# A change to a kernel

A Trainium2 kernel in raw Bass. Each change is traced through the code before it is run; then its result is given, and at the end why.

## The inputs

From the reference program:

~~~python
kernel_name = 'mk_adaln_d1_jaxref_r4_47b42b'
~~~

The reference program's inputs, by name, type and shape:

~~~text
L0_attn_input_: float32 [4, 512, 512]
L0_attn_in_proj_w: float32 [3136, 512]
L0_attn_conv1d_weight: float32 [2048, 1, 4]
L0_attn_conv1d_bias: float32 [2048]
L0_attn_z_bias: float32 [1024]
L0_attn_D: float32 [64]
L0_attn_out_proj_w: float32 [512, 1024]
L0_ffn_weight: float32 [512, 512]
L0_ffn_bias: float32 [512]
L0_c: float32 [4, 512]
L0_wmod: float32 [512, 3072]
~~~

## The kernel

This version passes the check below. Parts that the changes do not touch are left out, as marked.

~~~python
from contextlib import ExitStack
import concourse.bass as bass
from concourse import mybir
F32 = mybir.dt.float32
F32R = mybir.dt.float32r
ALU = mybir.AluOpType
ACT = mybir.ActivationFunctionType
P = 128
NB, L, D = 4, 512, 512
DI, NG, NS, NH = 1024, 8, 64, 64
HD = DI // NH
HG = NH // NG
KC = D // P
Q = 128
NC = L // Q
GP = NG // 2
NT = 6
KS = 4
BIG = 16384.0
DT_MAX = 87.0
EPS = 1e-5
# ... lines 22 to 38 left out
def wait(eng, sem, count):
    if not isinstance(count, int) or count > 0:
        eng.wait_ge(sem, count)
class Shared:
    pass
def adaln_kernel(nc, x, w_in, conv_w, conv_b, z_bias, d_skip, w_out, w_ffn, b_ffn, cond, w_mod, out):
    with ExitStack() as ctx:
        s = Shared()
        def sb(name, shape, dt=F32):
            return ctx.enter_context(nc.sbuf_tensor(name, shape, dt))
        s.bank = [ctx.enter_context(nc.psum_tensor(f"bank{i}", [P, 512], F32)) for i in range(8)]
        s.ident = sb("ident", [P, P])
        s.tri = sb("tri", [P, P])
        s.mod_t = sb("mod_t", [P, 4, KC, NB])
        s.y_d = nc.dram_tensor("y_scratch", (NG * P, NB * L), F32).ap()
        s.ea_d = nc.dram_tensor("ea_scratch", (NB * NH, L), F32).ap()
        s.dd_d = nc.dram_tensor("dd_scratch", (NB * NH, L), F32).ap()
        s.a_d = nc.dram_tensor("a_scratch", (2, NB * NH, L), F32).ap()
        s.na_d = nc.dram_tensor("na_scratch", (2, NB * NH, L), F32).ap()
        s.cd_d = nc.dram_tensor("cd_scratch", (NH, NB * NC), F32).ap()
        s.g_d = nc.dram_tensor("gate_scratch", (2, NB, D), F32).ap()
        with ExitStack() as main_ctx:
            def sbm(name, shape, dt=F32):
                return main_ctx.enter_context(nc.sbuf_tensor(name, shape, dt))
            s.h_hi = sbm("h_hi", [P, NB, KC, L], F32R)
            s.h_lo = sbm("h_lo", [P, NB, KC, L], F32R)
            s.w_hi = sbm("w_hi", [P, NT, KC, P], F32R)
            s.w_lo = sbm("w_lo", [P, NT, KC, P], F32R)
            s.R = sbm("R", [R_ALL, 2, 2, HG * Q], F32R)
            s.Lm = sbm("Lm", [R_ALL, 2, 2, Q], F32R)
            s.wend = sbm("wend", [P, GP, NB, NC, 2 * HG])
            s.gpc = sbm("gpc", [P, GP, 4 * (KS + 1) + 2])
            prologue(nc, s, x, w_in, conv_w, conv_b, z_bias, d_skip, cond, w_mod)
            main_part(nc, s, w_in)
        tail_part(nc, s, x, w_out, w_ffn, b_ffn, out)
def tile_rows(gp, t):
    if t < 2:
        return (2 * gp + t) * P
    if t < 4:
        return gp * P + (DI if t == 2 else DI + NG * NS)
    return (2 * gp + t - 4) * P + DI + 2 * NG * NS
def prologue(nc, s, x, w_in, conv_w, conv_b, z_bias, d_skip, cond, w_mod):
    with ExitStack() as ctx:
        def sb(name, shape, dt=F32):
# ... lines 83 to 106 stand in the diff
        sc_ready, sct_pe, sct_ready = sem("sc_ready"), sem("sct_pe"), sem("sct_ready")
# ... lines 108 to 237 stand in the diff
                dve.bn_stats(st[:, i % 2, :], xt[:, i % 4, :]).then_inc(ln_bn, 1)
                dve.wait_ge(ln_bn, i + 1)
                if i >= 2:
                    dve.wait_ge(ln_rs, i - 1)
                    dve.wait_ge(ln_n, i - 1)
                dve.bn_aggr(mv[:, i % 2, :], st[:, i % 2, :]).then_inc(ln_st, 1)
            def normalize(i):
                dve.wait_ge(ln_rs, i + 1)
                if i >= 2:
# ... lines 247 to 328 stand in the diff
            dve.tensor_scalar(rabs[:, 1, :], rabs[:, 1, :], 0.25, None, ALU.max).then_inc(gate_v, 1)
# ... lines 330 to 460 stand in the diff
    with ExitStack() as ctx:
        def sb(name, shape, dt=F32):
            return ctx.enter_context(nc.sbuf_tensor("m_" + name, shape, dt))
        def sem(name):
            return ctx.enter_context(nc.semaphore("m_" + name))
        wraw = sb("wraw", [P, 2, D])
        wst = sb("wst", [P, 2, 2 * P])
        gcs = sb("gcs", [P, 22])
        cd = sb("cd", [P, GP, HG, NB * NC])
        cv, th = sb("cv", [P, 2, L]), sb("th", [P, 2, L])
        xs, gate = sb("xs", [P, 2, 2, L]), sb("gate", [P, 2, 2, L])
        Bt = sb("Bt", [P, 2, L])
        Ct = sb("Ct", [P, 2, 2, L])
        ea, dd = sb("ea", [P, 2, 2, L]), sb("dd", [P, 2, 2, L])
        E, M = sb("E", [P, 4, 4 * Q]), sb("M", [P, 4, 4 * Q])
        Gm = sb("Gm", [P, 2, Q])
        Xp = sb("Xp", [P, 2, 2 * HG, 32])
        Xw = sb("Xw", [P, 2, HG * HD])
        BTs = sb("BTs", [P, P])
        S, S1 = sb("S", [P, HG * HD]), sb("S1", [P, HG * HD])
        y1 = sb("y1", [P, 2, 2, L])
        t1 = sb("t1", [P, 2, L])
        A, DB, YB, GB, SB = s.bank[0:2], s.bank[2:4], s.bank[4:6], s.bank[6], s.bank[7]
        cd_ready, zeroed, gcs_ready = sem("cd_ready"), sem("zeroed"), sem("gcs_ready")
        rl_ready, eb_ready, wraw_ready = ([sem(f"{n}{i}") for i in range(2)] for n in ("rl_ready", "eb_ready", "wraw_ready"))
        in_done, lin_done, tap_done, conv_done, tanh_done, silu_done = (
            sem(n) for n in ("in_done", "lin_done", "tap_done", "conv_done", "tanh_done", "silu_done"))
        d_done, exp_done, prep_done, gm_done, m_done, yd_done = (
            sem(n) for n in ("d_done", "exp_done", "prep_done", "gm_done", "m_done", "yd_done"))
        bt_done, bt_read, xp_done, xw_done, st_done, s_part, s_new, yo_done = (
            sem(n) for n in ("bt_done", "bt_read", "xp_done", "xw_done", "st_done", "s_part", "s_new", "yo_done"))
        yo_scaled, y1_done, t1_done, t2_done, y_out, y_stored = (
            sem(n) for n in ("yo_scaled", "y1_done", "t1_done", "t2_done", "y_out", "y_stored"))
        w_pe, w_copied, w_hi_done, w_lo_done = sem("w_pe"), sem("w_copied"), sem("w_hi_done"), sem("w_lo_done")
        block = ctx.enter_context(nc.Block())
        def run(eng, step):
            for b in range(4):
# ... lines 498 to 512 left out
        def _(sp):
            a_v = s.a_d.rearrange("r (b g q h) t -> r b g q h t", b=NB, g=GP, q=2)
# ... lines 515 to 519 left out
            def load_decays(st, c):
                for h in range(HG):
                    sp.dma_start(s.R[R_POS + h:R_ALL:HG, c % 2, :, h * Q:(h + 1) * Q].bitcast(F32),
                                 a_v[:, st.b, st.gp, :, h, tok(c)]).then_inc(rl_ready[c % 2], 16)
# ... lines 524 to 532 left out
            def load_weights(gp, t):
                for_pair = w_rows(gp, t)
                sp.dma_start(wraw[:, t % 2, :], for_pair).then_inc(wraw_ready[t % 2], 16)
# ... lines 536 to 574 left out
        def _(pe):
# ... lines 576 to 589 left out
            def decays(st, c, sl):
                q, hh = sl // 2, sl % 2
                if sl == 0:
                    pe.wait_ge(rl_ready[c % 2], st.n(2 * 160, (c // 2 + 1) * 160))
                wait(pe, exp_done, st.n(16, 4 * c + sl - 1))
                pe.matmul(DB[sl % 2][:, :], s.Lm[:, c % 2, q, :], s.R[:, c % 2, q, hh * 512:(hh + 1) * 512],
                          start=True, stop=True).then_inc(d_done, 1)
# ... lines 597 to 607 left out
            def weights(gp, n):
                t, hh = n // 2, n % 2
# ... lines 610 to 670 left out
        def _(act):
            def linear(st, t):
# ... lines 673 to 676 left out
                scale, bias = (gcs[:, o + KS - 1:o + KS], gcs[:, o + KS:o + KS + 1]) if t < 4 else (1.0, gcs[:, 16 + t:17 + t])
# ... lines 678 to 842 left out
        def _(pool):
# ... lines 844 to 864 left out
            def split(gp, n):
                w = slice(2 * (n % 2), 2 * (n % 2) + 2)
                src = wst[:, n % 2, :].rearrange("p (k r) -> p k r", k=2)
                pool.wait_ge(w_copied, gp * 12 + n + 1)
                pool.tensor_tensor(s.w_lo[:, n // 2, w, :], src, s.w_hi[:, n // 2, w, :].bitcast(F32),
                                   ALU.subtract).then_inc(w_lo_done, 1)
# ... lines 871 to 891 left out
def tail_part(nc, s, x, w_out, w_ffn, b_ffn, out):
    with ExitStack() as ctx:
        def sb(name, shape, dt=F32):
            return ctx.enter_context(nc.sbuf_tensor("t_" + name, shape, dt))
        def sem(name):
            return ctx.enter_context(nc.semaphore("t_" + name))
# ... lines 898 to 903 left out
        half, eps = sb("half", [P, 1]), sb("eps", [P, 1])
        wo_raw, wf_raw = sb("wo_raw", [P, 2, DI]), sb("wf_raw", [P, 2, D])
        alpha, bias = sb("alpha", [P, D]), sb("bias", [P, D])
# ... lines 907 to 910 left out
        xt, x2 = sb("xt", [P, TT, D]), sb("x2", [P, TT, D])
        att, xn = sb("att", [P, 2, D]), sb("xn", [P, 2, D])
        st_, mv, rstd = sb("st", [P, 2, 6]), sb("mv", [P, 2, 2]), sb("rstd", [P, 2, 2])
        hf = sb("hf", [P, 2, KC, P])
        h_hi, h_lo = sb("h_hi", [P, 2, KC, P], F32R), sb("h_lo", [P, 2, KC, P], F32R)
        f1, o = sb("f1", [P, 2, D]), sb("o", [P, 2, D])
        OB, TB, FB, WB = s.bank[0:2], s.bank[2:4], s.bank[4:6], s.bank[6:8]
        d_wo, d_wf, d_y, d_x, d_out = (
            [sem(f"{n}{i}") for i in range(m)] for n, m in (("d_wo", 2), ("d_wf", 2), ("d_y", 4), ("d_x", 4), ("d_out", 2)))
        d_g, konst = sem("d_g"), sem("konst")
        w_pe, w_act, w_dve, sg_half = sem("w_pe"), sem("w_act"), sem("w_dve"), sem("sg_half")
# ... lines 922 to 986 left out
            def split(st):
                act.wait_ge(d_y[st.b], st.gp * 16 + 16)
                wait(act, op_done, st.n(1, -1))
                act.activation(y_hi[:, st.b % 2, :, :], yt[:, st.b, :, :], ACT.Copy).then_inc(yhi_done, 1)
# ... lines 991 to 1018 left out
            def split(st):
                pool.wait_ge(yhi_done, st.n(1, 1))
                pool.tensor_tensor(y_lo[:, st.b % 2, :, :], yt[:, st.b, :, :], y_hi[:, st.b % 2, :, :].bitcast(F32),
                                   ALU.subtract).then_inc(ylo_done, 1)
# ... lines 1023 to 1060 left out
            def normalize(st):
                dve.wait_ge(rs_done, st.n(1, 1))
                wait(dve, tr_done, st.n(1, -1))
                dve.tensor_scalar(xn[:, st.b % 2, :], x2[:, st.b, :], mv[:, st.b % 2, 0:1], rstd[:, st.b % 2, 1:2],
                                  ALU.subtract, ALU.mult).then_inc(xn_done, 1)
            def split(st):
                dve.wait_ge(hf_done, st.n(1, 1))
                wait(dve, ffn_done, st.n(1, -1))
                dve.tensor_copy(h_hi[:, st.b % 2, :, :], hf[:, st.b % 2, :, :]).then_inc(hhi_done, 1)
                dve.wait_ge(hhi_done, st.n(1, 1))
                dve.tensor_tensor(h_lo[:, st.b % 2, :, :], hf[:, st.b % 2, :, :], h_hi[:, st.b % 2, :, :].bitcast(F32),
                                  ALU.subtract).then_inc(hlo_done, 1)
# ... lines 1073 to 1121 left out
            def turn(st):
                i = st.b % 2
                pe.wait_ge(xn_done, st.n(1, 1))
                wait(pe, hf_done, st.n(1, -1))
                for k in range(KC):
                    ins = pe.transpose(TB[i][:, k * P:(k + 1) * P], xn[:, i, k * P:(k + 1) * P], s.ident[:, :])
                ins.then_inc(tr_done, 1)
# ... lines 1129 to 1188 left out
~~~

## The check

Each version is built for the chip and then run in the instruction-level simulator with its race detector on. The run must end, and the outputs must be finite and agree with the reference within bounds. A version can fail by a data race, a semaphore race, a deadlock, NaN or inf, wrong values, a read of memory that it has not written, or a refusal by the build. The simulator fills memory that was never written with NaN and refuses most reads of bytes that still belong to an earlier tile.

## Change 1, to the kernel above

~~~diff
--- before.py
+++ after.py
@@ -83,24 +83,23 @@
             return ctx.enter_context(nc.sbuf_tensor("p_" + name, shape, dt))
         def sem(name):
             return ctx.enter_context(nc.semaphore("p_" + name))
-        c4, th4, sc4 = sb("c4", [NB, D]), sb("th4", [NB, D]), sb("sc4", [NB, D])
         scT = sb("scT", [P, KC, NB])
         wm = sb("wm", [P, 2, KC, D])
         xt, xn = sb("xt", [P, 4, D]), sb("xn", [P, 2, D])
         st, mv, rstd = sb("st", [P, 2, 6]), sb("mv", [P, 2, 2]), sb("rstd", [P, 2, 2])
-        half = sb("half", [P, 1])
+        half, minus_one = sb("half", [P, 1]), sb("minus_one", [P, 1])
         hf = sb("hf", [P, 2, L])
         stage = sb("stage", [R_ALL, HG * Q])
         lstage = sb("lstage", [R_ALL, Q])
-        wa_raw = sb("wa_raw", [NH, D])
         wa_hi, wa_lo = sb("wa_hi", [P, KC, 192], F32R), sb("wa_lo", [P, KC, 192], F32R)
-        wraw = sb("wraw", [P, 2, D])
+        wraw, wst = sb("wraw", [P, 2, D]), sb("wst", [P, 2, 2 * P])
         rows, rabs, rsg = sb("rows", [NB, 2, D]), sb("rabs", [NB, 2, D]), sb("rsg", [NB, 2, D])
+        c4, th4, sc4 = rsg[:, 0, :], rabs[:, 0, :], rabs[:, 1, :]
         chunk_on = sb("chunk_on", [P, L])
-        dcol = sb("dcol", [P, 1])
-        r, e, den, sv, tt, pl, dt, tmp = [sb(f"a{i}", [P, L]) for i in range(8)]
-        ahi = sb("ahi", [P, L], F32R)
-        cde = sb("cde", [P, NC])
+        dcol, dhalf = sb("dcol", [P, 1]), sb("dhalf", [P, 1])
+        R_, E_, DEN, SV, TT_, PL, DT, TMP = [sb(f"a{i}", [P, 2, L]) for i in range(8)]
+        cde = sb("cde", [P, 2, NC])
+        wa_raw = TMP[0:NH, 0, :]
         d_c, d_wa, d_small, d_scr, d_gate = sem("d_c"), sem("d_wa"), sem("d_small"), sem("d_scr"), sem("d_gate")
         d_x, d_wm, d_w = [sem(f"d_x{i}") for i in range(4)], [sem(f"d_wm{i}") for i in range(2)], [sem(f"d_w{i}") for i in range(2)]
         konst, kcopy = sem("konst"), sem("kcopy")
@@ -108,130 +107,165 @@
         th_ready, mod_pe, mod_ready = sem("th_ready"), sem("mod_pe"), sem("mod_ready")
         gate_abs, gate_v, gate_ready = sem("gate_abs"), sem("gate_v"), sem("gate_ready")
         ln_bn, ln_st, ln_eps, ln_rs, ln_n = sem("ln_bn"), sem("ln_st"), sem("ln_eps"), sem("ln_rs"), sem("ln_n")
-        t_pe, h_act, h_hi, h_lo = sem("t_pe"), sem("h_act"), sem("h_hi"), sem("h_lo")
-        wa_pe, wa_act, wa_dve = sem("wa_pe"), sem("wa_act"), sem("wa_dve")
-        wt_pe, w_act, w_dve = sem("wt_pe"), sem("w_act"), sem("w_dve")
-        a_pe, a_act, a_v, we_pe, we_ev = sem("a_pe"), sem("a_act"), sem("a_v"), sem("we_pe"), sem("we_ev")
-        N_SMALL = 2 * 16 + GP + 2
-        A_DD, A_SUM, A_PARTS, A_END, A_EA, A_ALL = 23, 25, 29, 30, 31, 31
+        t_pe, h_hi, h_act = sem("t_pe"), sem("h_hi"), sem("h_act")
+        h_lo = [sem("h_lo_pool"), sem("h_lo_dve")]
+        wa_pe, wa_act, wa_dve, dh_ready = sem("wa_pe"), sem("wa_act"), sem("wa_dve"), sem("dh_ready")
+        wt_pe, w_act, w_pool = sem("wt_pe"), sem("w_act"), sem("w_pool")
+        a_pe, a_act, a_v, a_pool, we_pe, we_ev = sem("a_pe"), sem("a_act"), sem("a_v"), sem("a_pool"), sem("we_pe"), sem("we_ev")
+        N_SMALL = 10 + 2
+        A_DT, A_SUM, A_END, A_DD, A_LO, A_ALL = 14, 16, 17, 18, 19, 19
+        B_ABS, B_EXP, B_HI, B_EA, B_CD, B_WE, B_NEG, B_ALL = 1, 2, 3, 4, 5, 6, 7, 7
         SEC = [1, 0, 4, 3, 2, 5]
-        MOD_BANK = [6, 7, 0, 1]
+        MOD, DTB, GATE, WB, WE = (s.bank[6], s.bank[2]), s.bank[0:2], s.bank[3:5], s.bank[5:7], (s.bank[7], s.bank[0])
         block = ctx.enter_context(nc.Block())
         @block.sync
         def _(sp):
-            sp.dma_start(c4[:, :], cond).then_inc(d_c, 16)
             wmv = w_mod.rearrange("(k p) n -> p k n", p=P)
             xv = x.rearrange("b (t p) d -> (b t) p d", p=P)
-            sp.dma_start(xt[:, 0, :], xv[0]).then_inc(d_x[0], 16)
-            for n in range(2):
-                sp.dma_start(wm[:, n, :, :], wmv[:, :, SEC[n] * D:(SEC[n] + 1) * D]).then_inc(d_wm[n], 16)
-            for i in range(1, 4):
-                sp.dma_start(xt[:, i, :], xv[i]).then_inc(d_x[i], 16)
-            sp.dma_start(wa_raw[:, :], w_in[2 * DI + 2 * NG * NS:, :]).then_inc(d_wa, 16)
+            def load_x(i):
+                if i >= 4:
+                    sp.wait_ge(ln_n, i - 3)
+                sp.dma_start(xt[:, i % 4, :], xv[i]).then_inc(d_x[i % 4], 16)
+            def load_section(n):
+                if n >= 2:
+                    sp.wait_ge(mod_pe, n - 1)
+                sp.dma_start(wm[:, n % 2, :, :], wmv[:, :, SEC[n] * D:(SEC[n] + 1) * D]).then_inc(d_wm[n % 2], 16)
+            def load_weights(t):
+                if t >= 2:
+                    sp.wait_ge(wt_pe, 2 * (t - 2) + 2)
+                sp.dma_start(wraw[:, t % 2, :], w_in[tile_rows(0, t):tile_rows(0, t) + P, :]).then_inc(d_w[t % 2], 16)
+            sp.dma_start(c4, cond).then_inc(d_c, 16)
+            load_section(0)
+            load_x(0)
+            load_x(1)
+            load_section(1)
+            load_x(2)
+            load_x(3)
+            sp.dma_start(wa_raw, w_in[2 * DI + 2 * NG * NS:, :]).then_inc(d_wa, 16)
             for i in range(4, 16):
-                sp.wait_ge(ln_n, i - 3)
-                sp.dma_start(xt[:, i % 4, :], xv[i]).then_inc(d_x[i % 4], 16)
-            for n in range(2, 4):
-                sp.wait_ge(mod_pe, n - 1)
-                sp.dma_start(wm[:, n % 2, :, :], wmv[:, :, SEC[n] * D:(SEC[n] + 1) * D]).then_inc(d_wm[n % 2], 16)
-            for t in range(2):
-                sp.dma_start(wraw[:, t, :], w_in[tile_rows(0, t):tile_rows(0, t) + P, :]).then_inc(d_w[t], 16)
+                load_x(i)
+            load_section(2)
+            load_section(3)
+            for t in range(NT):
+                load_weights(t)
+            load_section(4)
+            load_section(5)
             for pb in range(2):
                 rows2 = slice(pb * P, pb * P + P)
-                n0 = A_ALL * pb
-                sp.wait_ge(a_v, n0 + A_DD)
-                sp.dma_start(s.dd_d[rows2, :], den[:, :]).then_inc(d_scr, 16)
-                sp.wait_ge(a_v, n0 + A_PARTS)
-                sp.dma_start(s.a_d[0, rows2, :], ahi[:, :].bitcast(F32)).then_inc(d_scr, 16)
-                sp.dma_start(s.a_d[1, rows2, :], sv[:, :]).then_inc(d_scr, 16)
-                sp.dma_start(s.na_d[0, rows2, :], r[:, :]).then_inc(d_scr, 16)
-                sp.dma_start(s.na_d[1, rows2, :], dt[:, :]).then_inc(d_scr, 16)
-                sp.wait_ge(a_v, n0 + A_EA)
-                sp.dma_start(s.ea_d[rows2, :], tt[:, :]).then_inc(d_scr, 16)
-                sp.wait_ge(a_act, 5 * pb + 5)
+                sp.wait_ge(a_v, A_ALL * pb + A_DD)
+                sp.dma_start(s.dd_d[rows2, :], DEN[:, pb, :]).then_inc(d_scr, 16)
+                sp.wait_ge(a_v, A_ALL * pb + A_LO)
+                sp.dma_start(s.a_d[0, rows2, :], E_[:, pb, :]).then_inc(d_scr, 16)
+                sp.dma_start(s.a_d[1, rows2, :], SV[:, pb, :]).then_inc(d_scr, 16)
+                sp.wait_ge(a_act, B_ALL * pb + B_NEG)
+                sp.dma_start(s.na_d[0, rows2, :], R_[:, pb, :]).then_inc(d_scr, 16)
+                sp.wait_ge(a_pool, 4 * pb + 4)
+                sp.dma_start(s.na_d[1, rows2, :], DT[:, pb, :]).then_inc(d_scr, 16)
+                sp.dma_start(s.ea_d[rows2, :], TT_[:, pb, :]).then_inc(d_scr, 16)
                 for q in range(2):
                     b = 2 * pb + q
                     with nc.allow_non_contiguous_dma(reason="a few decays per head"):
-                        sp.dma_start(s.cd_d[:, b * NC:(b + 1) * NC], cde[64 * q:64 * q + 64, :]).then_inc(d_scr, 16)
-            for n in range(4, 6):
-                sp.wait_ge(mod_pe, n - 1)
-                sp.dma_start(wm[:, n % 2, :, :], wmv[:, :, SEC[n] * D:(SEC[n] + 1) * D]).then_inc(d_wm[n % 2], 16)
-            for t in range(2, NT):
-                sp.wait_ge(wt_pe, 2 * (t - 2) + 2)
-                sp.dma_start(wraw[:, t % 2, :], w_in[tile_rows(0, t):tile_rows(0, t) + P, :]).then_inc(d_w[t % 2], 16)
+                        sp.dma_start(s.cd_d[:, b * NC:(b + 1) * NC], cde[64 * q:64 * q + 64, pb, :]).then_inc(d_scr, 16)
             sp.wait_ge(gate_ready, 2)
             sp.dma_start(s.g_d.rearrange("g b d -> b g d"), rows[:, :, :]).then_inc(d_gate, 16)
             sp.wait_ge(d_scr, 16 * 16)
             sp.wait_ge(d_gate, 16)
         @block.gpsimd
         def _(pool):
+            pool.memset(half[:, :], -0.5)
+            pool.memset(minus_one[:, :], -1.0).then_inc(konst, 1)
+            pool.wait_ge(konst, 1)
             pool.memset(s.ident[:, :], 0.0).then_inc(konst, 1)
-            pool.wait_ge(konst, 1)
-            pool.memset(s.tri[:, :], 0.125).then_inc(konst, 1)
             pool.wait_ge(konst, 2)
-            pool.memset(stage[:, :], 0.0).then_inc(konst, 1)
-            pool.wait_ge(konst, 3)
-            pool.memset(lstage[0:64, :], 0.0).then_inc(konst, 1)
-            pool.wait_ge(konst, 4)
-            pool.memset(lstage[64:96, :], 1.0).then_inc(konst, 1)
-            pool.wait_ge(konst, 5)
-            pool.memset(half[:, :], -0.5).then_inc(konst, 1)
-            pool.wait_ge(konst, 6)
-            pool.memset(chunk_on[:, :], 1.0).then_inc(konst, 1)
-            pool.wait_ge(konst, 7)
             pool.affine_select(out=s.ident[:, :], in_=s.ident[:, :], compare_op=ALU.not_equal, fill=1.0,
                                base=0, pattern=[[-1, P]], channel_multiplier=1).then_inc(konst, 1)
-            pool.wait_ge(konst, 8)
-            pool.affine_select(out=s.tri[:, :], in_=s.tri[:, :], compare_op=ALU.is_ge, fill=0.0,
-                               base=0, pattern=[[1, P]], channel_multiplier=-1).then_inc(konst, 1)
-            mrow = stage[0:64, :].rearrange("p (h s) -> p h s", h=HG)
-            pool.wait_ge(konst, 9)
-            pool.affine_select(out=mrow, in_=mrow, compare_op=ALU.is_ge, fill=-BIG,
-                               base=0, pattern=[[0, HG], [1, Q]], channel_multiplier=-2).then_inc(konst, 1)
-            lrow = lstage[0:64, :].rearrange("p (z r) -> p z r", r=2)
-            pool.wait_ge(konst, 10)
-            pool.affine_select(out=lrow, in_=lrow, compare_op=ALU.not_equal, fill=1.0,
-                               base=0, pattern=[[-1, Q // 2], [0, 2]], channel_multiplier=1).then_inc(konst, 1)
-            drow = stage[64:80, :].rearrange("p (h s) -> p h s", h=HG)
-            pool.wait_ge(konst, 11)
-            pool.affine_select(out=drow, in_=drow, compare_op=ALU.not_equal, fill=1.0,
-                               base=0, pattern=[[-1, HG], [0, Q]], channel_multiplier=1).then_inc(konst, 1)
-            pool.wait_ge(konst, 12)
-            pool.affine_select(out=drow, in_=drow, compare_op=ALU.not_equal, fill=1.0,
-                               base=-HG, pattern=[[-1, HG], [0, Q]], channel_multiplier=1).then_inc(konst, 1)
-            cmv = chunk_on[:, :].rearrange("p (c q) -> p c q", q=Q)
-            pool.wait_ge(konst, 13)
-            pool.affine_select(out=cmv, in_=cmv, compare_op=ALU.not_equal, fill=0.0,
-                               base=0, pattern=[[0, NC], [1, Q]], channel_multiplier=0).then_inc(konst, 1)
-            pool.wait_ge(konst, 14)
+            pool.wait_ge(konst, 3)
             pool.memset(wa_hi[:, :, :].bitcast(F32), 0.0).then_inc(konst, 1)
-            pool.wait_ge(konst, 15)
+            pool.wait_ge(konst, 4)
             pool.memset(wa_lo[:, :, :].bitcast(F32), 0.0).then_inc(konst, 1)
-            for i in range(16):
-                pool.wait_ge(ln_st, i + 1)
-                if i >= 2:
-                    pool.wait_ge(ln_n, i - 1)
-                pool.tensor_scalar(rstd[:, i % 2, 0:1], mv[:, i % 2, 1:2], EPS, None, ALU.add).then_inc(ln_eps, 1)
-                pool.wait_ge(ln_eps, i + 1)
-                pool.tensor_tensor(rstd[:, i % 2, 1:2], rstd[:, i % 2, 0:1], half[:, :], ALU.pow).then_inc(ln_rs, 1)
+            def low_part(n):
+                b, k = n // KC, n % KC
+                pool.wait_ge(h_act, n + 1)
+                pool.tensor_tensor(s.h_lo[:, b, k, :], hf[:, n % 2, :], s.h_hi[:, b, k, :].bitcast(F32),
+                                   ALU.subtract).then_inc(h_lo[0], 1)
+            def decay_constants():
+                pool.memset(s.tri[:, :], 0.125).then_inc(konst, 1)
+                pool.wait_ge(konst, 6)
+                pool.memset(stage[:, :], 0.0).then_inc(konst, 1)
+                pool.wait_ge(konst, 7)
+                pool.memset(lstage[0:64, :], 0.0).then_inc(konst, 1)
+                pool.wait_ge(konst, 8)
+                pool.memset(lstage[64:96, :], 1.0).then_inc(konst, 1)
+                pool.wait_ge(konst, 9)
+                pool.memset(chunk_on[:, :], 1.0).then_inc(konst, 1)
+                pool.wait_ge(konst, 10)
+                pool.affine_select(out=s.tri[:, :], in_=s.tri[:, :], compare_op=ALU.is_ge, fill=0.0,
+                                   base=0, pattern=[[1, P]], channel_multiplier=-1).then_inc(konst, 1)
+                mrow = stage[0:64, :].rearrange("p (h s) -> p h s", h=HG)
+                pool.wait_ge(konst, 11)
+                pool.affine_select(out=mrow, in_=mrow, compare_op=ALU.is_ge, fill=-BIG,
+                                   base=0, pattern=[[0, HG], [1, Q]], channel_multiplier=-2).then_inc(konst, 1)
+                lrow = lstage[0:64, :].rearrange("p (z r) -> p z r", r=2)
+                pool.wait_ge(konst, 12)
+                pool.affine_select(out=lrow, in_=lrow, compare_op=ALU.not_equal, fill=1.0,
+                                   base=0, pattern=[[-1, Q // 2], [0, 2]], channel_multiplier=1).then_inc(konst, 1)
+                drow = stage[64:80, :].rearrange("p (h s) -> p h s", h=HG)
+                pool.wait_ge(konst, 13)
+                pool.affine_select(out=drow, in_=drow, compare_op=ALU.not_equal, fill=1.0,
+                                   base=0, pattern=[[-1, HG], [0, Q]], channel_multiplier=1).then_inc(konst, 1)
+                pool.wait_ge(konst, 14)
+                pool.affine_select(out=drow, in_=drow, compare_op=ALU.not_equal, fill=1.0,
+                                   base=-HG, pattern=[[-1, HG], [0, Q]], channel_multiplier=1).then_inc(konst, 1)
+                cmv = chunk_on[:, :].rearrange("p (c q) -> p c q", q=Q)
+                pool.wait_ge(konst, 15)
+                pool.affine_select(out=cmv, in_=cmv, compare_op=ALU.not_equal, fill=0.0,
+                                   base=0, pattern=[[0, NC], [1, Q]], channel_multiplier=0).then_inc(konst, 1)
+            for i in range(16 + 5):
+                if i < 16:
+                    pool.wait_ge(ln_st, i + 1)
+                    if i >= 2:
+                        pool.wait_ge(ln_n, i - 1)
+                    pool.tensor_scalar(rstd[:, i % 2, 0:1], mv[:, i % 2, 1:2], EPS, None, ALU.add).then_inc(ln_eps, 1)
+                    pool.wait_ge(ln_eps, i + 1)
+                    pool.tensor_tensor(rstd[:, i % 2, 1:2], rstd[:, i % 2, 0:1], half[:, :], ALU.pow).then_inc(ln_rs, 1)
+                if i >= 5 and i % 2 == 1:
+                    low_part(i - 5)
+            pool.wait_ge(konst, 5)
+            decay_constants()
+            def reciprocals(pb):
+                for x_in, x_out, ready in ((DEN, TMP, 2), (DT, DEN, A_DT)):
+                    pool.wait_ge(a_v, A_ALL * pb + ready)
+                    pool.tensor_tensor(x_out[:, pb, :], x_in[:, pb, :], minus_one[:, 0:1].broadcast_to([P, L]),
+                                       ALU.pow).then_inc(a_pool, 1)
+            def scale(pb):
+                pool.wait_ge(a_act, B_ALL * pb + B_EA)
+                pool.tensor_scalar(TT_[:, pb, :], TT_[:, pb, :], 0.125, None, ALU.mult).then_inc(a_pool, 1)
+                pool.wait_ge(a_v, A_ALL * pb + A_LO)
+                pool.tensor_scalar(DT[:, pb, :], SV[:, pb, :], -1.0, None, ALU.mult).then_inc(a_pool, 1)
+            def weights(n):
+                t, w = n // 2, slice(2 * (n % 2), 2 * (n % 2) + 2)
+                pool.wait_ge(w_act, n + 1)
+                pool.tensor_tensor(s.w_lo[:, t, w, :], wst[:, n % 2, :].rearrange("p (k r) -> p k r", k=2),
+                                   s.w_hi[:, t, w, :].bitcast(F32), ALU.subtract).then_inc(w_pool, 1)
+            for pb in range(2):
+                reciprocals(pb)
+                for n in range(NT * pb, NT * pb + NT):
+                    weights(n)
+                scale(pb)
             pool.wait_ge(d_small, 16 * N_SMALL)
         @block.vector
         def _(dve):
             dve.wait_ge(d_c, 16)
             dve.wait_ge(th_ready, 1)
-            dve.scalar_tensor_tensor(out=sc4[:, :], in0=th4[:, :], scalar=1.0, in1=c4[:, :],
+            dve.scalar_tensor_tensor(out=sc4, in0=th4, scalar=1.0, in1=c4,
                                      op0=ALU.add, op1=ALU.mult).then_inc(sc_ready, 1)
             dve.wait_ge(sct_pe, 1)
             dve.tensor_scalar(scT[:, :, :], s.bank[4][:, 0:KC * NB].rearrange("p (k b) -> p k b", k=KC),
                               0.5, None, ALU.mult).then_inc(sct_ready, 1)
-            dve.wait_ge(konst, 16)
-            for i in range(4):
-                dve.tensor_copy(s.R[:, i // 2, i % 2, :], stage[:, :]).then_inc(kcopy, 1)
-                dve.tensor_copy(s.Lm[:, i // 2, i % 2, :], lstage[:, :]).then_inc(kcopy, 1)
             def modulation(n):
-                dve.wait_ge(mod_pe, n + 1)
+                dve.wait_ge(mod_pe, n // 2 * 2 + 2)
                 dve.tensor_scalar(s.mod_t[:, n, :, :],
-                                  s.bank[MOD_BANK[n]][:, 0:KC * NB].rearrange("p (k b) -> p k b", k=KC),
+                                  MOD[n // 2][:, n * KC * NB:(n + 1) * KC * NB].rearrange("p (k b) -> p k b", k=KC),
                                   1.0 - n % 2, None, ALU.add).then_inc(mod_ready, 1)
             def statistics(i):
                 dve.wait_ge(d_x[i % 4], 16 * (i // 4 + 1))
@@ -247,82 +281,65 @@
                     dve.wait_ge(t_pe, i - 1)
                 dve.tensor_scalar(xn[:, i % 2, :], xt[:, i % 4, :], mv[:, i % 2, 0:1], rstd[:, i % 2, 1:2],
                                   ALU.subtract, ALU.mult).then_inc(ln_n, 1)
-            def split(b, k):
-                n = b * KC + k
+            def low_part(n):
+                b, k = n // KC, n % KC
                 dve.wait_ge(h_act, n + 1)
-                dve.tensor_copy(s.h_hi[:, b, k, :], hf[:, n % 2, :]).then_inc(h_hi, 1)
-                dve.wait_ge(h_hi, n + 1)
                 dve.tensor_tensor(s.h_lo[:, b, k, :], hf[:, n % 2, :], s.h_hi[:, b, k, :].bitcast(F32),
-                                  ALU.subtract).then_inc(h_lo, 1)
+                                  ALU.subtract).then_inc(h_lo[1], 1)
             statistics(0)
-            modulation(0)
-            modulation(1)
-            for i in range(16):
+            for i in range(16 + 5):
                 if i < 15:
                     statistics(i + 1)
-                normalize(i)
+                if i >= 5 and i % 2 == 0:
+                    low_part(i - 5)
+                if i < 16:
+                    normalize(i)
                 if i == 3:
+                    modulation(0)
+                    modulation(1)
                     dve.wait_ge(wa_act, 1)
                     dve.tensor_tensor(wa_lo[:, :, 64:128], s.bank[5][:, 0:KC * NH].rearrange("p (k h) -> p k h", k=KC),
                                       wa_hi[:, :, 64:128].bitcast(F32), ALU.subtract).then_inc(wa_dve, 1)
-                if i % 4 == 3:
-                    for k in range(KC):
-                        split(i // 4, k)
+            dve.wait_ge(d_small, 16 * N_SMALL)
+            dve.tensor_scalar(dhalf[:, :], dcol[:, :], 0.5, None, ALU.mult).then_inc(dh_ready, 1)
             count = [0]
             def link(ins):
                 count[0] += 1
                 ins.then_inc(a_v, 1)
                 dve.wait_ge(a_v, count[0])
             for pb in range(2):
+                r, e, den, sv, tt, pl, dt, tmp = (t[:, pb, :] for t in (R_, E_, DEN, SV, TT_, PL, DT, TMP))
                 dve.wait_ge(a_pe, pb + 1)
-                if pb:
-                    dve.wait_ge(d_scr, 16 * 8)
-                    dve.wait_ge(a_act, 5)
-                link(dve.tensor_scalar(r[:, :], s.bank[4 + pb][:, :], 0.0, None, ALU.max))
-                dve.wait_ge(a_act, 5 * pb + 2)
-                link(dve.tensor_scalar(den[:, :], e[:, :], 2.0, None, ALU.add))
-                link(dve.reciprocal(tmp[:, :], den[:, :]))
-                link(dve.tensor_tensor(sv[:, :], e[:, :], tmp[:, :], ALU.mult))
-                link(dve.tensor_tensor(tt[:, :], sv[:, :], sv[:, :], ALU.mult))
-                link(dve.tensor_scalar(pl[:, :], tt[:, :], 1.0 / 17, 1.0 / 15, ALU.mult, ALU.add))
-                for k in (13, 11, 9, 7, 5, 3):
-                    link(dve.tensor_tensor(pl[:, :], pl[:, :], tt[:, :], ALU.mult))
-                    link(dve.tensor_scalar(pl[:, :], pl[:, :], 1.0 / k, None, ALU.add))
-                link(dve.tensor_tensor(pl[:, :], pl[:, :], tt[:, :], ALU.mult))
-                link(dve.scalar_tensor_tensor(out=pl[:, :], in0=pl[:, :], scalar=1.0, in1=sv[:, :],
-                                              op0=ALU.add, op1=ALU.mult))
-                link(dve.scalar_tensor_tensor(out=dt[:, :], in0=pl[:, :], scalar=2.0, in1=r[:, :],
-                                              op0=ALU.mult, op1=ALU.add))
-                link(dve.reciprocal(den[:, :], dt[:, :]))
-                dve.wait_ge(d_small, 16 * N_SMALL)
-                link(dve.tensor_scalar(den[:, :], den[:, :], dcol[:, 0:1], 0.5, ALU.mult, ALU.mult))
-                assert count[0] == A_ALL * pb + A_DD
-                link(dve.tensor_scalar(tmp[:, :], dt[:, :], DT_MAX, -1.0, ALU.min, ALU.mult))
-                link(dve.tensor_tensor_scan(out=pl[:, :], data0=chunk_on[:, :], data1=tmp[:, :], initial=0.0,
+                link(dve.tensor_scalar(r, DTB[pb][:, :], 0.0, None, ALU.max))
+                dve.wait_ge(a_act, B_ALL * pb + B_EXP)
+                link(dve.tensor_scalar(den, e, 2.0, None, ALU.add))
+                dve.wait_ge(a_pool, 4 * pb + 1)
+                link(dve.tensor_tensor(sv, e, TMP[:, pb, :], ALU.mult))
+                link(dve.tensor_tensor(tt, sv, sv, ALU.mult))
+                link(dve.tensor_scalar(pl, tt, 1.0 / 17, None, ALU.mult))
+                for k in (15, 13, 11, 9, 7, 5, 3):
+                    link(dve.scalar_tensor_tensor(out=pl, in0=pl, scalar=1.0 / k, in1=tt, op0=ALU.add, op1=ALU.mult))
+                link(dve.scalar_tensor_tensor(out=pl, in0=pl, scalar=1.0, in1=sv, op0=ALU.add, op1=ALU.mult))
+                link(dve.scalar_tensor_tensor(out=dt, in0=pl, scalar=2.0, in1=r, op0=ALU.mult, op1=ALU.add))
+                link(dve.tensor_scalar(tmp, dt, DT_MAX, -1.0, ALU.min, ALU.mult))
+                dve.wait_ge(konst, 16)
+                link(dve.tensor_tensor_scan(out=pl, data0=chunk_on[:, :], data1=tmp, initial=0.0,
                                             op0=ALU.mult, op1=ALU.add))
-                link(dve.tensor_copy(ahi[:, :], pl[:, :]))
-                link(dve.tensor_tensor(sv[:, :], pl[:, :], ahi[:, :].bitcast(F32), ALU.subtract))
-                link(dve.tensor_scalar(r[:, :], ahi[:, :].bitcast(F32), -1.0, None, ALU.mult))
-                link(dve.tensor_scalar(dt[:, :], sv[:, :], -1.0, None, ALU.mult))
-                assert count[0] == A_ALL * pb + A_PARTS
-                plv = pl[:, :].rearrange("p (c q) -> p c q", q=Q)
-                link(dve.tensor_tensor(tmp[:, :].rearrange("p (c q) -> p c q", q=Q),
+                assert count[0] == A_ALL * pb + A_SUM
+                plv = pl.rearrange("p (c q) -> p c q", q=Q)
+                link(dve.tensor_tensor(tmp.rearrange("p (c q) -> p c q", q=Q),
                                        plv[:, :, Q - 1:Q].broadcast_to([P, NC, Q]), plv, ALU.subtract))
-                dve.wait_ge(a_act, 5 * pb + 3)
-                link(dve.tensor_scalar(tt[:, :], tt[:, :], 0.125, None, ALU.mult))
-                assert count[0] == A_ALL * pb + A_EA
-                dve.wait_ge(we_pe, pb + 1)
-                for c in range(NC):
-                    for q in range(2):
-                        ins = dve.tensor_copy(
-                            s.wend[:, :, 2 * pb + q, c, :],
-                            s.bank[7 - pb][:, c * P + q * 64:c * P + q * 64 + 64].rearrange("p (g h) -> p g h", g=GP))
-                    ins.then_inc(we_ev, 1)
+                dve.wait_ge(dh_ready, 1)
+                dve.wait_ge(a_pool, 4 * pb + 2)
+                link(dve.tensor_scalar(den, den, dhalf[:, 0:1], None, ALU.mult))
+                dve.wait_ge(a_act, B_ALL * pb + B_HI)
+                link(dve.tensor_tensor(sv, pl, e, ALU.subtract))
+                assert count[0] == A_ALL * pb + A_LO
             modulation(2)
             modulation(3)
             dve.wait_ge(gate_abs, 2)
             for n in range(2):
-                dve.tensor_scalar(rsg[:, n, :], s.bank[2 + n][0:NB, :], 0.0, 2.0, ALU.is_ge, ALU.mult).then_inc(gate_v, 1)
+                dve.tensor_scalar(rsg[:, n, :], GATE[n][0:NB, :], 0.0, 2.0, ALU.is_ge, ALU.mult).then_inc(gate_v, 1)
             dve.wait_ge(gate_v, 2)
             dve.tensor_scalar(rsg[:, :, :], rsg[:, :, :], -1.0, None, ALU.add).then_inc(gate_v, 1)
             dve.tensor_scalar(rabs[:, 0, :], rabs[:, 0, :], 0.25, 0.5, ALU.max, ALU.mult).then_inc(gate_v, 1)
@@ -330,131 +347,167 @@
             dve.wait_ge(gate_v, 5)
             for n in range(2):
                 dve.tensor_tensor(rows[:, n, :], rsg[:, n, :], rabs[:, n, :], ALU.mult).then_inc(gate_ready, 1)
-            for n in range(2 * NT):
-                t, hh = n // 2, n % 2
-                dve.wait_ge(w_act, n + 1)
-                dve.tensor_tensor(s.w_lo[:, t, 2 * hh:2 * hh + 2, :],
-                                  s.bank[hh][:, 0:2 * P].rearrange("p (k r) -> p k r", k=2),
-                                  s.w_hi[:, t, 2 * hh:2 * hh + 2, :].bitcast(F32), ALU.subtract).then_inc(w_dve, 1)
         @block.scalar
         def _(act):
-            cwv = conv_w.rearrange("(t p) o k -> p t (o k)", p=P)
-            cbv = conv_b.rearrange("(t p) -> p t", p=P)
-            zbv = z_bias.rearrange("(t p) -> p t", p=P)
+            cwv = conv_w.rearrange("(g p) o k -> p g (o k)", p=P)
+            cbv = conv_b.rearrange("(g p o) -> p g o", p=P, o=1)
+            zbv = z_bias.rearrange("(g p o) -> p g o", p=P, o=1)
             dv = d_skip.rearrange("(h o) -> h o", o=1)
             act.wait_ge(d_c, 16)
-            act.activation(th4[:, :], c4[:, :], ACT.Tanh, scale=0.5).then_inc(th_ready, 1)
+            act.activation(th4, c4, ACT.Tanh, scale=0.5).then_inc(th_ready, 1)
             with nc.allow_non_contiguous_dma(reason="small vectors laid out by partition"):
-                for g in range(GP):
-                    for t in range(4):
-                        n, o = tile_rows(g, t) // P, t * (KS + 1)
-                        act.dma_start(s.gpc[:, g, o:o + KS], cwv[:, n, :]).then_inc(d_small, 16)
-                        act.dma_start(s.gpc[:, g, o + KS:o + KS + 1], cbv[:, n:n + 1]).then_inc(d_small, 16)
-                    act.dma_start(s.gpc[:, g, 20:22], zbv[:, 2 * g:2 * g + 2]).then_inc(d_small, 16)
+                for t in range(4):
+                    n = slice(t, 8, 2) if t < 2 else slice(4 * t, 4 * t + 4)
+                    o = t * (KS + 1)
+                    act.dma_start(s.gpc[:, :, o:o + KS], cwv[:, n, :]).then_inc(d_small, 16)
+                    act.dma_start(s.gpc[:, :, o + KS:o + KS + 1], cbv[:, n, :]).then_inc(d_small, 16)
+                for t in range(2):
+                    act.dma_start(s.gpc[:, :, 20 + t:21 + t], zbv[:, t:8:2, :]).then_inc(d_small, 16)
                 act.dma_start(dcol[0:64, :], dv).then_inc(d_small, 16)
                 act.dma_start(dcol[64:128, :], dv).then_inc(d_small, 16)
-            act.wait_ge(konst, 16)
+            act.wait_ge(konst, 5)
             act.wait_ge(wa_pe, 1)
             act.activation(wa_hi[:, :, 64:128], s.bank[5][:, 0:KC * NH].rearrange("p (k h) -> p k h", k=KC),
                            ACT.Copy).then_inc(wa_act, 1)
             act.wait_ge(mod_ready, 2)
-            for n in range(NB * KC):
+            def make_h(n):
                 b, k = n // KC, n % KC
                 act.wait_ge(t_pe, 4 * b + 4)
+                scale, bias = s.mod_t[:, 0, k, b:b + 1], s.mod_t[:, 1, k, b:b + 1]
+                act.activation(s.h_hi[:, b, k, :], s.bank[4 * (b % 2) + k][:, :], ACT.Identity, scale=scale, bias=bias).then_inc(h_hi, 1)
                 if n >= 2:
-                    act.wait_ge(h_lo, n - 1)
-                act.activation(hf[:, n % 2, :], s.bank[k][:, :], ACT.Identity, scale=s.mod_t[:, 0, k, b:b + 1],
-                               bias=s.mod_t[:, 1, k, b:b + 1]).then_inc(h_act, 1)
-            for pb in range(2):
-                n0 = A_ALL * pb
-                act.wait_ge(a_v, n0 + 1)
-                act.activation(e[:, :], s.bank[4 + pb][:, :], ACT.Abs).then_inc(a_act, 1)
-                act.wait_ge(a_act, 5 * pb + 1)
-                act.activation(e[:, :], e[:, :], ACT.Exp, scale=-1.0).then_inc(a_act, 1)
-                act.wait_ge(a_v, n0 + A_SUM)
-                act.activation(tt[:, :], pl[:, :], ACT.Exp).then_inc(a_act, 1)
-                act.wait_ge(a_v, n0 + A_END)
-                act.activation(tmp[:, :], tmp[:, :], ACT.Exp).then_inc(a_act, 1)
-                act.activation(cde[:, :], pl[:, :].rearrange("p (c q) -> p c q", q=Q)[:, :, Q - 1], ACT.Exp)\
+                    act.wait_ge(h_lo[n % 2], n // 2)
+                act.activation(hf[:, n % 2, :], s.bank[4 * (b % 2) + k][:, :], ACT.Identity, scale=scale, bias=bias).then_inc(h_act, 1)
+            def softplus_inputs(pb):
+                act.wait_ge(a_v, A_ALL * pb + 1)
+                act.activation(E_[:, pb, :], DTB[pb][:, :], ACT.Abs).then_inc(a_act, 1)
+                act.wait_ge(a_act, B_ALL * pb + B_ABS)
+                act.activation(E_[:, pb, :], E_[:, pb, :], ACT.Exp, scale=-1.0).then_inc(a_act, 1)
+            def decays(pb):
+                act.wait_ge(a_v, A_ALL * pb + A_SUM)
+                act.activation(E_[:, pb, :].bitcast(F32R), PL[:, pb, :], ACT.Copy).then_inc(a_act, 1)
+                act.activation(TT_[:, pb, :], PL[:, pb, :], ACT.Exp).then_inc(a_act, 1)
+                act.activation(cde[:, pb, :], PL[:, pb, :].rearrange("p (c q) -> p c q", q=Q)[:, :, Q - 1], ACT.Exp)\
                    .then_inc(a_act, 1)
-            for n in range(2):
-                act.wait_ge(mod_pe, 5 + n)
-                act.activation(rabs[:, n, :], s.bank[2 + n][0:NB, :], ACT.Abs).then_inc(gate_abs, 1)
-            for n in range(2 * NT):
+                act.wait_ge(a_v, A_ALL * pb + A_END)
+                act.activation(TMP[:, pb, :], TMP[:, pb, :], ACT.Exp).then_inc(a_act, 1)
+                act.wait_ge(a_act, B_ALL * pb + B_HI)
+                act.activation(R_[:, pb, :], E_[:, pb, :], ACT.Copy, scale=-1.0).then_inc(a_act, 1)
+            def end_decays(pb):
+                act.wait_ge(we_pe, pb + 1)
+                for c in range(NC):
+                    act.activation(s.wend[:, :, 2 * pb:2 * pb + 2, c, :],
+                                   WE[pb][:, c * P:(c + 1) * P].rearrange("p (q g h) -> p g q h", q=2, g=GP),
+                                   ACT.Copy).then_inc(we_ev, 1)
+            def weights(n):
                 t, hh = n // 2, n % 2
                 act.wait_ge(wt_pe, n + 1)
                 act.activation(s.w_hi[:, t, 2 * hh:2 * hh + 2, :],
-                               s.bank[hh][:, 0:2 * P].rearrange("p (k r) -> p k r", k=2), ACT.Copy).then_inc(w_act, 1)
+                               WB[hh][:, 0:2 * P].rearrange("p (k r) -> p k r", k=2), ACT.Copy)
+                if n >= 2:
+                    act.wait_ge(w_pool, n - 1)
+                act.activation(wst[:, hh, :], WB[hh][:, 0:2 * P], ACT.Copy).then_inc(w_act, 1)
+            for n in range(16):
+                make_h(n)
+            softplus_inputs(0)
+            act.wait_ge(konst, 16)
+            for i in range(4):
+                act.activation(s.R[:, i // 2, i % 2, :], stage[:, :], ACT.Copy).then_inc(kcopy, 1)
+                act.activation(s.Lm[:, i // 2, i % 2, :], lstage[:, :], ACT.Copy).then_inc(kcopy, 1)
+            for n in range(NT):
+                weights(n)
+            decays(0)
+            softplus_inputs(1)
+            for n in range(NT, 2 * NT):
+                weights(n)
+            decays(1)
+            end_decays(0)
+            end_decays(1)
+            for n in range(2):
+                act.wait_ge(mod_pe, 5 + n)
+                act.activation(rabs[:, n, :], GATE[n][0:NB, :], ACT.Abs).then_inc(gate_abs, 1)
         @block.tensor
         def _(pe):
             pe.wait_ge(sc_ready, 1)
-            pe.wait_ge(konst, 8)
+            pe.wait_ge(konst, 3)
             for k in range(KC):
                 ins = pe.transpose(s.bank[4][:, k * NB:(k + 1) * NB], sc4[:, k * P:(k + 1) * P], s.ident[0:NB, 0:NB])
             ins.then_inc(sct_pe, 1)
             def section(n):
                 pe.wait_ge(d_wm[n % 2], 16 * (n // 2 + 1))
+                if n >= 2:
+                    pe.wait_ge(mod_ready, 2)
                 for m in range(KC):
                     for k in range(KC):
-                        ins = pe.matmul(s.bank[MOD_BANK[n]][:, m * NB:(m + 1) * NB],
+                        ins = pe.matmul(MOD[n // 2][:, (n * KC + m) * NB:(n * KC + m + 1) * NB],
                                         wm[:, n % 2, k, m * P:(m + 1) * P], scT[:, k, :],
                                         start=(k == 0), stop=(k == KC - 1))
                 ins.then_inc(mod_pe, 1)
-            pe.wait_ge(sct_ready, 1)
-            section(0)
-            section(1)
+            def turn(i):
+                b = i // 4
+                pe.wait_ge(ln_n, i + 1)
+                if i == 4:
+                    pe.wait_ge(mod_ready, 2)
+                    pe.wait_ge(wa_dve, 1)
+                if b >= 2 and i % 4 == 0:
+                    pe.wait_ge(h_act, 4 * (b - 1))
+                for k in range(KC):
+                    ins = pe.transpose(s.bank[4 * (b % 2) + k][:, (i % 4) * P:(i % 4 + 1) * P], xn[:, i % 2, k * P:(k + 1) * P],
+                                       s.ident[:, :])
+                ins.then_inc(t_pe, 1)
+            def dt_inputs(pb):
+                pe.wait_ge(wa_dve, 1)
+                for i in range(2):
+                    pe.wait_ge(h_lo[i], 4 * pb + 4)
+                n = 0
+                for q in range(2):
+                    b, w = 2 * pb + q, slice(64 - 64 * q, 192 - 64 * q)
+                    for k in range(KC):
+                        for wt, h in ((wa_hi, s.h_hi), (wa_hi, s.h_lo), (wa_lo, s.h_hi)):
+                            ins = pe.matmul(DTB[pb][:, :], wt[:, k, w], h[:, b, k, :],
+                                            start=(n == 0), stop=(n == 23))
+                            n += 1
+                ins.then_inc(a_pe, 1)
+            def end_decays(pb):
+                pe.wait_ge(a_act, B_ALL * pb + B_WE)
+                for c in range(NC):
+                    ins = pe.transpose(WE[pb][:, c * P:(c + 1) * P], TMP[:, pb, c * P:(c + 1) * P], s.ident[:, :])
+                ins.then_inc(we_pe, 1)
             pe.wait_ge(d_wa, 16)
             for k in range(KC):
                 ins = pe.transpose(s.bank[5][:, k * NH:(k + 1) * NH], wa_raw[:, k * P:(k + 1) * P],
                                    s.ident[0:NH, 0:NH])
             ins.then_inc(wa_pe, 1)
-            for i in range(16):
-                b = i // 4
-                pe.wait_ge(ln_n, i + 1)
-                if b and i % 4 == 0:
-                    pe.wait_ge(h_act, 4 * b)
-                for k in range(KC):
-                    ins = pe.transpose(s.bank[k][:, (i % 4) * P:(i % 4 + 1) * P], xn[:, i % 2, k * P:(k + 1) * P],
-                                       s.ident[:, :])
-                ins.then_inc(t_pe, 1)
-            for pb in range(2):
-                pe.wait_ge(wa_dve, 1)
-                pe.wait_ge(h_lo, 8 * pb + 8)
-                n = 0
-                for q in range(2):
-                    b, w = 2 * pb + q, slice(64 - 64 * q, 192 - 64 * q)
-                    for k in range(KC):
-                        for wt, h in ((wa_hi, s.h_hi), (wa_hi, s.h_lo), (wa_lo, s.h_hi)):
-                            ins = pe.matmul(s.bank[4 + pb][:, :], wt[:, k, w], h[:, b, k, :],
-                                            start=(n == 0), stop=(n == 23))
-                            n += 1
-                ins.then_inc(a_pe, 1)
-            pe.wait_ge(h_act, 16)
+            for i in range(4):
+                turn(i)
+            pe.wait_ge(sct_ready, 1)
+            section(0)
+            section(1)
+            for i in range(4, 16):
+                turn(i)
+            pe.wait_ge(h_act, 12)
+            dt_inputs(0)
             section(2)
             section(3)
-            pe.wait_ge(mod_ready, 2)
-            for pb in range(2):
-                pe.wait_ge(a_act, 5 * pb + 4)
-                for c in range(NC):
-                    ins = pe.transpose(s.bank[7 - pb][:, c * P:(c + 1) * P], tmp[:, c * P:(c + 1) * P], s.ident[:, :])
-                ins.then_inc(we_pe, 1)
+            dt_inputs(1)
+            pe.wait_ge(h_act, 16)
+            for n in range(2 * NT):
+                t, hh = n // 2, n % 2
+                pe.wait_ge(d_w[t % 2], 16 * (t // 2 + 1))
+                if n >= 2:
+                    pe.wait_ge(w_act, n - 1)
+                for k in range(2):
+                    ins = pe.transpose(WB[hh][:, k * P:(k + 1) * P],
+                                       wraw[:, t % 2, (2 * hh + k) * P:(2 * hh + k + 1) * P], s.ident[:, :])
+                ins.then_inc(wt_pe, 1)
             for n in range(2):
                 pe.wait_ge(d_wm[n], 48)
                 for k in range(KC):
-                    ins = pe.matmul(s.bank[2 + n][0:NB, :], scT[:, k, :], wm[:, n, k, :],
+                    ins = pe.matmul(GATE[n][0:NB, :], scT[:, k, :], wm[:, n, k, :],
                                     start=(k == 0), stop=(k == KC - 1))
                 ins.then_inc(mod_pe, 1)
-            for n in range(2 * NT):
-                t, hh = n // 2, n % 2
-                pe.wait_ge(d_w[t % 2], 16 * (t // 2 + 1))
-                if n == 0:
-                    pe.wait_ge(mod_ready, 4)
-                if n >= 2:
-                    pe.wait_ge(w_dve, n - 1)
-                for k in range(2):
-                    ins = pe.transpose(s.bank[hh][:, k * P:(k + 1) * P],
-                                       wraw[:, t % 2, (2 * hh + k) * P:(2 * hh + k + 1) * P], s.ident[:, :])
-                ins.then_inc(wt_pe, 1)
+            for pb in range(2):
+                end_decays(pb)
 def halves_before(b, k):
     return sum(slot < 16 * (b - 2) + k for slot in W_SLOT)
 def main_part(nc, s, w_in):
~~~

### Trace

1. The diff, in order.
- SBUF: `c4, th4, sc4` become views of `rsg`/`rabs`. `wa_raw` becomes `TMP[0:NH, 0, :]`. `minus_one`, `wst` and `dhalf` are new, and eight work tiles gain a `pb` axis.
- Semaphores: `h_lo` becomes a list, and `a_pool`, `w_pool` and `dh_ready` are added. `N_SMALL` and the `A_*`/`B_*` counts are new.
- PSUM: MOD (6, 2), DTB (0, 1), GATE (3, 4), WB (5, 6), WE (7, 0).
- SP: helper functions, a new load order, new scratch-store waits.
- Pool: `konst` renumbered; even `low_part`, powers, `scale`, `weights`.
- DVE: odd `low_part`, a shorter chain. The gate reads from GATE and the weight split is gone.
- ACT: merged small DMAs, `make_h`, constant copies, decays, `wend`, weights.
- PE: `turn` alternates banks, and sections, gates and decays move.

2. Space. Persistent plus main: 1280 + 65536 + 24576 + 16384 + 2048 + 4096 + 352 = 114272 bytes. Prologue: scT 64, wm 16384, xt 8192, xn 4096, statistics 80, two constants 8, hf 4096, stage 4096, lstage 512, wa 6144, wraw 4096, wst 2048, rows/rabs/rsg 12288, chunk_on 2048, dcol/dhalf 8, work 32768, cde 32 = 96960. The total is 211232, under the about 208 KiB usable by the Trainium skill's SBUF page. The slack of about 1,600 exceeds any rounding of ten small tiles to 32 bytes. The unchanged main part totals 97880 above the same base, which is more. It fits.

3. `konst`: minus_one 1, ident 2, select 3, wa_hi 4, wa_lo 5, tri 6, stage 7, lstage 8 and 9, chunk_on 10, tri select 11, mrow 12, lrow 13, drow 14 and 15, chunk select 16. Each waits for its predecessor. PE needs ident: `wait_ge(konst, 3)`. ACT needs the wa memsets: 5. The copies and the scan need 16. `half` has no increment of its own; is it finished at 1? Each Q7 core runs its share of `half` before its share of `minus_one`, whose increment needs all cores. Closed.

4. Aliases. `th4` (rabs 0) and `c4` (rsg 0) are read, then `sc4` (rabs 1) is written; these are disjoint. Late `rabs` writes follow `mod_pe` 5, after PE read `sc4`, and ACT's `mod_ready` wait covers DVE's reads. `wa_raw` sits in TMP: is it overwritten early? Pool writes TMP at `a_v` 2, behind `a_pe` 1, which PE issues after the wa transposes. Closed.

5. Layer norm loop. Pool takes n = 0, 2, ..., 14 at i = 5, ..., 19; DVE takes 1, ..., 15 at i = 6, ..., 20. ACT at n=2 waits `h_lo[0]` >= 1, at n=3 `h_lo[1]` >= 1, at n=15 `h_lo[1]` >= 7, each meaning n-2 is done. Does it deadlock? At DVE i=3, `normalize(3)` gives `ln_n` 4. PE does `turn(3)`, then sections 0 and 1, and DVE's modulations release ACT. `turn(4)` needs `ln_n` 5 and `wa_dve` 1, both ahead on DVE. At i=6 `low_part(1)` needs `t_pe` 4 only. At i=9 pool needs n=4, so `t_pe` 8, so `ln_n` 8, given at i=7 with `ln_rs` 8 issued before pool's `low_part(2)`. At i=13 n=8 needs `ln_n` 12 from i=11. At i=17 n=12 needs `ln_n` 16 from i=15. No cycle.

6. Banks for `turn`: b=0 uses 0-3, b=1 uses 4-7. Bank 4's scT read is covered by `sct_ready`, bank 5 by `wa_dve`, bank 6 by `mod_ready` 2. b=2 waits `h_act` 4, b=3 `h_act` 8: the readers of the same banks two batches back. DTB and bank 2 follow `h_act` 12; banks 4-7 follow `h_act` 16. WE[1] is bank 0, last read by ACT's Abs for pb=0, before `B_WE`. GATE[0], bank 3, was last read at n=11. Modulation waits for both sections of a pair, so DVE never reads bank 6 or 2 while PE writes it. `start` clears bits in that bank, but every earlier m group is finished and its data stay.

7. DVE chain counts: r 1, den 2, sv 3, tt 4, pl 5, seven steps 6-12, pl 13, dt 14, tmp 15, scan 16, tmp 17, den 18, sv 19. They match A_DT, A_SUM, A_END, A_DD and A_LO. The polynomial starts at tt/17 and each step does (pl+1/k)·tt, the same value as before; `dhalf` supplies the factor 0.5.

8. ACT counts per pb: Abs 1, Exp 2, E copy 3, TT 4, cde 5, TMP exp 6, negation 7, as in B_*. E is overwritten at `A_SUM`, after DVE used it at 3. R_ is overwritten after DVE's 14. DVE's subtraction waits `B_HI`. Pool: TMP 1, DEN 2, TT 3, DT 4. DEN is rewritten at `a_v` 14, after DVE saw `a_pool` 1. DVE's 18 waits `4 * pb + 2`. DT is rewritten after `A_LO`, beyond DVE's 15. Store waits cover the producers; eight stores per pb give 16·16.

9. Late cycle check. ACT `weights(0..5)` need pool weights, behind `reciprocals(0)`, which needs `a_v` 14 and `a_act` 2 from `softplus_inputs(0)`, issued earlier. The scan's konst 16 comes earlier on pool. `softplus_inputs(1)` needs `a_v` 20: DVE's 18 needs `a_pool` 2, 19 needs `decays(0)`, which precedes it. ACT `weights(6)` needs `w_pool` 5, before `scale(0)`. `weights(8)` needs pool `weights(6)`, behind `a_v` 33, which needs `a_act` 9, already issued. SP's `load_weights(5)` needs `wt_pe` 8; sections 4 and 5 follow, and PE wants them only after all twelve weights. What PE's last decays wait for, `a_act` 6 and 13, comes from ACT's `decays(0)` and `decays(1)`, queued before ACT's wait on `we_pe`. No cycle.

10. Weights. PE rewrites WB[hh] at n after `w_act` n-1. ACT rewrites `wst` after `w_pool` n-1. `w_hi` has no increment, but ACT is strict FIFO and the following `wst` instruction increments. Pool touches only SBUF (`wst`), never WB.

11. Layouts. Conv tiles `slice(t, 8, 2)` equal 2g+t; t=2 gives 8-11, t=3 gives 12-15, as `tile_rows` does. DMA count 8 + 2 + 2 = 12 = N_SMALL, waited only in full. `wend` reads column q·64+g·16+h, as before. Shapes are [P, 4, 2, 16] on both sides.

12. Legality. Is the power with a broadcast `minus_one` a new hazard? `half` already uses pow on this engine, and den >= 2; dt's reciprocal has the same domain as before. The skill does not say how accurate pow is. The `Copy` with scale -1 is covered by func(scale·x + bias).

13. No fault was found. The riskiest new access is pool's overwrite of DEN and TMP under DVE's chain, closed by `dve.wait_ge(a_pool, 4 * pb + 1)`, `dve.wait_ge(a_pool, 4 * pb + 2)` and the `a_v` waits. The forecast is a pass, with leftover doubt about the new pow and ACT operand forms.

Verdict before the run: it passes the check (chance of passing: 88 in 100).

### Result

The version passed the check.

## Why change 1 passed

A near version deadlocked:

~~~text
DeadlockException: Deadlock detected!
simulate(): machine quiescent with 45 timeline(s) still parked — deadlock:
  core 0 I-269: parked on SemWait { wait: SyncWait { sync_type: semaphore, id: 139, ant_name: Some("p_w_act"), wait_mode: sem_ge_imm, wait_value: Some(1), wait_reg: None }, receive_overhead_ns: 35 }
  core 0 I-485: parked on SemWait { wait: SyncWait { sync_type: semaphore, id: 144, ant_name: Some("p_a_pool"), wait_mode: sem_ge_imm, wait_value: Some(1), wait_reg: None }, receive_overhead_ns: 7 }
[cut]
~~~

From that version to this one (the hunks that bear on the fault; 3 others are left out):

~~~diff
--- before.py
+++ after.py
@@ -233,5 +233,15 @@
             pool.wait_ge(konst, 5)
             decay_constants()
-            for n in range(2 * NT):
+            def reciprocals(pb):
+                for x_in, x_out, ready in ((DEN, TMP, 2), (DT, DEN, A_DT)):
+                    pool.wait_ge(a_v, A_ALL * pb + ready)
+                    pool.tensor_tensor(x_out[:, pb, :], x_in[:, pb, :], minus_one[:, 0:1].broadcast_to([P, L]),
+                                       ALU.pow).then_inc(a_pool, 1)
+            def scale(pb):
+                pool.wait_ge(a_act, B_ALL * pb + B_EA)
+                pool.tensor_scalar(TT_[:, pb, :], TT_[:, pb, :], 0.125, None, ALU.mult).then_inc(a_pool, 1)
+                pool.wait_ge(a_v, A_ALL * pb + A_LO)
+                pool.tensor_scalar(DT[:, pb, :], SV[:, pb, :], -1.0, None, ALU.mult).then_inc(a_pool, 1)
+            def weights(n):
                 t, w = n // 2, slice(2 * (n % 2), 2 * (n % 2) + 2)
                 pool.wait_ge(w_act, n + 1)
@@ -239,12 +249,8 @@
                                    s.w_hi[:, t, w, :].bitcast(F32), ALU.subtract).then_inc(w_pool, 1)
             for pb in range(2):
-                for n, (x_in, x_out, ready) in enumerate(((DEN, TMP, 2), (DT, DEN, A_DT))):
-                    pool.wait_ge(a_v, A_ALL * pb + ready)
-                    pool.tensor_tensor(x_out[:, pb, :], x_in[:, pb, :], minus_one[:, 0:1].broadcast_to([P, L]),
-                                       ALU.pow).then_inc(a_pool, 1)
-                pool.wait_ge(a_act, B_ALL * pb + B_EA)
-                pool.tensor_scalar(TT_[:, pb, :], TT_[:, pb, :], 0.125, None, ALU.mult).then_inc(a_pool, 1)
-                pool.wait_ge(a_v, A_ALL * pb + A_LO)
-                pool.tensor_scalar(DT[:, pb, :], SV[:, pb, :], -1.0, None, ALU.mult).then_inc(a_pool, 1)
+                reciprocals(pb)
+                for n in range(NT * pb, NT * pb + NT):
+                    weights(n)
+                scale(pb)
             pool.wait_ge(d_small, 16 * N_SMALL)
         @block.vector
@@ -409,10 +415,12 @@
                 act.activation(s.R[:, i // 2, i % 2, :], stage[:, :], ACT.Copy).then_inc(kcopy, 1)
                 act.activation(s.Lm[:, i // 2, i % 2, :], lstage[:, :], ACT.Copy).then_inc(kcopy, 1)
-            softplus_inputs(1)
-            for n in range(2 * NT):
+            for n in range(NT):
                 weights(n)
             decays(0)
+            softplus_inputs(1)
+            for n in range(NT, 2 * NT):
+                weights(n)
+            decays(1)
             end_decays(0)
-            decays(1)
             end_decays(1)
             for n in range(2):
~~~

It holds because Pool, ACT and DVE each queue the decay and weight work in an order the others can meet. The place most easily broken is DVE's third link: `dve.wait_ge(a_pool, 4 * pb + 1)` needs Pool's first power, queued by `reciprocals(pb)` ahead of `weights(n)`.

In the near version, Pool ran all twelve weight subtractions first, beginning with `pool.wait_ge(w_act, n + 1)`, i.e. 1. ACT ran `softplus_inputs(1)` before any weight, so it waited for `a_v` 19 + 1 = 20. DVE stood at `a_v` 2, waiting for `a_pool` 1. The cycle is Pool on ACT, ACT on DVE, DVE on Pool. The message prints two of these waits, `p_w_act` 1 (likely Pool) and `p_a_pool` 1 (likely DVE). ACT's wait on `a_v` is likely among the cut ones.

Now ACT issues `weights(0..5)` and `decays(0)` before `softplus_inputs(1)`, and Pool issues `reciprocals(0)` before any weight. The `a_v` 20 wait is met, since link 18 needs `a_pool` 2 and link 19 needs `decays(0)`, both already ahead. The rule is in the code: a queue issues nothing past an unmet wait. Whether either edit alone would break the cycle is not run.

On a chip. No chip run of this version is shown, and a pass in the simulator leaves that open.

The trace in hindsight. The forecast was right. Step 9 decided it: it traced `a_v` 20, `a_pool` 2, `w_pool` 5, `a_v` 33 and `wt_pe` 8 against queue order, and all recount correctly. The byte sums in step 2 (114272, 96960, 97880) and the counts in steps 7 and 8 also recount.

Step 5, "`low_part(1)` needs `t_pe` 4 only", is false: it waits for `h_act` 2, and ACT's `make_h(1)` also stands behind `mod_ready` 2, `wa_pe` 1 and `konst` 5. All are met earlier.

Step 13 ranks the overwrite of DEN and TMP as riskiest; the near run shows the order of the queues was the fragile point. The build and run settle step 12's doubts for the simulator: the broadcast power and the scaled Copy are accepted, within the bounds.

To carry over. When work moves to another engine and interleaves with a chain that crosses three queues, write out each queue's order and follow every wait back to its increment, checking that nothing queued ahead of that increment depends on the waiter.
